# A change to a kernel

A Trainium2 kernel in raw Bass. Each change is traced through the code before it is run; then its result is given, and at the end why.

## The inputs

The reference program's inputs, by name, type and shape:

~~~text
dense_ctx: float32 [512, 16]
ids: int32 [512, 32]
tbl_0: float32 [1000, 64]
tbl_1: float32 [1250, 64]
tbl_2: float32 [1250, 64]
tbl_3: float32 [1250, 64]
tbl_4: float32 [1000, 64]
tbl_5: float32 [1250, 64]
tbl_6: float32 [125000, 64]
tbl_7: float32 [12500, 64]
tbl_8: float32 [1250, 64]
tbl_9: float32 [1000, 64]
tbl_10: float32 [12500, 64]
tbl_11: float32 [1250, 64]
tbl_12: float32 [1000, 64]
tbl_13: float32 [1000, 64]
tbl_14: float32 [1250, 64]
tbl_15: float32 [1250, 64]
tbl_16: float32 [1000, 64]
tbl_17: float32 [1250, 64]
tbl_18: float32 [1250, 64]
tbl_19: float32 [1250, 64]
tbl_20: float32 [1250, 64]
tbl_21: float32 [1000, 64]
tbl_22: float32 [1250, 64]
tbl_23: float32 [125000, 64]
tbl_24: float32 [12500, 64]
tbl_25: float32 [125000, 64]
tbl_26: float32 [1250, 64]
tbl_27: float32 [1000, 64]
tbl_28: float32 [1250, 64]
tbl_29: float32 [1250, 64]
tbl_30: float32 [1250, 64]
tbl_31: float32 [1250, 64]
W_top1: float32 [512, 512]
b_top1: float32 [512]
W_top2: float32 [512, 256]
b_top2: float32 [256]
W_top3: float32 [256, 1]
L0_rec_kernel: float32 [64, 496, 64]
~~~

## The kernel

This version passes the check below.

~~~python
from contextlib import ExitStack
import numpy as np
import concourse.bass as bass
from concourse import mybir
ALU = mybir.AluOpType
ACT = mybir.ActivationFunctionType
F32 = mybir.dt.float32
F32R = mybir.dt.float32r
I32 = mybir.dt.int32
B, F, E = 512, 32, 64
D1, D2, DENSE = 512, 256, 16
P = 128
BT = B // P
NC = F // 2
NPAIR = F * (F - 1) // 2
ZT = (NPAIR + DENSE) // P
CHUNK_UNITS = 4
CHUNK_BLOCKS = 2 * CHUNK_UNITS
CHUNK = CHUNK_BLOCKS * P
K_SLOTS = 3
SLOTS = 3
PROD_SLOTS = 6
SPLIT_SLOTS = 2
X_SLOTS = 6
SEL_AT = 31
def pair_index(i, j):
    return i * (2 * F - i - 1) // 2 + j - i - 1
def make_blocks():
    blocks = []
    for j in range(2, F):
        blocks += [(a, j) for a in range(j // 2)]
        if j % 4 == 3:
            blocks += [(j // 2 - 1, j - 2), (j // 2, j)]
    return [block for n in range(0, len(blocks), 2) for block in sorted(blocks[n:n + 2])]
def block_pairs(a, j):
    return [(i, j) for i in (2 * a, 2 * a + 1) if i < j]
def place_rows(blocks):
    room = [[32] * 4 for _ in range(ZT)]
    room[ZT - 1][3] -= DENSE
    tile, odd, places, rows = 0, None, [], np.full(NPAIR + DENSE, -1, np.int64)
    for a, j in blocks:
        pairs = block_pairs(a, j)
        if not any(room[tile]):
            tile += 1
        quad = int(np.argmax(room[tile])) if len(pairs) == 2 or odd is None else odd
        if len(pairs) == 1:
            odd = quad if odd is None else None
        full = 32 - (DENSE if (tile, quad) == (ZT - 1, 3) else 0)
        at = full - room[tile][quad]
        room[tile][quad] -= len(pairs)
        assert room[tile][quad] >= 0
        for k, (i, j) in enumerate(pairs):
            rows[tile * P + 32 * quad + at + k] = pair_index(i, j)
        places.append((tile, quad, at, at == 0, room[tile][quad] == 0))
    rows[rows < 0] = NPAIR + np.arange(DENSE)
    return places, rows
BLOCKS = make_blocks()
PLACES, Z_ROWS = place_rows(BLOCKS)
NU = len(BLOCKS) // 2
N_CHUNKS = NU // CHUNK_UNITS
Z_CLOSES = [max(n for n, p in enumerate(PLACES) if p[0] == t) for t in range(ZT)]
Z_SIGNALS = sorted(set(Z_CLOSES) | set(range(3, 2 * NU, 4)))
Z_ROWS_LAST = P - DENSE
ALONE_UNTIL = 12
GROUPS = [(f,) for f in range(1, ALONE_UNTIL)] + [(f, f + 1) for f in range(ALONE_UNTIL, F, 2)]
def group_of(f):
    return next(g for g, fields in enumerate(GROUPS) if f in fields)
def z_signal(block):
    return 1 + sum(n < block for n in Z_SIGNALS)
def make_steps():
    lat, first, row = 0.2, 5.0, 1.06
    unit_t, sum_t, turn_t, mult_t, klo_t, khi_t, pool_t = 0.88, 1.0, 0.43, 1.2, 1.15, 1.05, 2.4
    arrive = [first + row * BT * (f + 1) for f in range(F)]
    pool_free = arrive[-1]
    pe = act = dve = pool = 0.0
    steps, on_pool = [], []
    split_end, hl_turned, hl_out, xt_out, klo_end = [], [], [], [], []
    unit_end, mult_end, sums_end, slot_free = [], [], [], []
    hl_of = {f: g for g, fields in enumerate(GROUPS) for f in fields}
    def split(g):
        nonlocal act, dve
        free = hl_turned[g - SPLIT_SLOTS] if g >= SPLIT_SLOTS else 0.0
        act = max(act, arrive[GROUPS[g][-1]], free + lat) + 0.2 + 0.21 * len(GROUPS[g])
        dve = max(dve, act + lat) + 0.1 + 0.27 * len(GROUPS[g])
        split_end.append(dve)
        steps.append(("split", g))
    def ksplit(m):
        nonlocal act, dve, pool
        free = unit_end[CHUNK_UNITS * (m - K_SLOTS + 1) - 1] if m >= K_SLOTS else 0.0
        act = max(act, free + lat, 6.0 + 3 * m) + khi_t
        if act > pool_free:
            pool = max(pool, act + lat) + pool_t
            klo_end.append(pool)
            on_pool.append(m)
        else:
            dve = max(dve, act + lat) + klo_t
            klo_end.append(dve)
        steps.append(("ksplit", m))
    def slot():
        return slot_free[-SLOTS] + lat if len(slot_free) >= SLOTS else 0.0
    for m in range(K_SLOTS):
        ksplit(m)
    while len(sums_end) < NU // 2 - 1:
        options = []
        g, c, u, v = len(hl_out), len(xt_out), len(unit_end), len(sums_end)
        if g < len(split_end):
            options.append((max(pe, split_end[g] + lat, slot()), 0, "hl"))
        if c < NC:
            at = max(arrive[2 * c + 1], xt_out[-1] + lat if c else 0.0)
            options.append((max(pe, at), 1, "xt"))
        if u < NU:
            pair = BLOCKS[2 * u:2 * u + 2]
            groups = [hl_of[j] for _, j in pair]
            enough = u < PROD_SLOTS or len(sums_end) > (u - PROD_SLOTS) // 2
            if max(groups) < g and max(a for a, _ in pair) < c and enough:
                at = max(hl_out[k] for k in groups) + lat
                options.append((max(pe, at, slot(), klo_end[u // CHUNK_UNITS] + lat), 2, "unit"))
        if 2 * v + 2 <= u and v < NU // 2 - 1:
            options.append((max(pe, mult_end[2 * v + 1] + lat), 3, "sum"))
        soon = min(options)[0] if options else 1e9
        if len(split_end) < len(GROUPS):
            g = len(split_end)
            if arrive[GROUPS[g][-1]] <= soon and (g < SPLIT_SLOTS or g - SPLIT_SLOTS < len(hl_turned)):
                split(g)
                continue
        at, _, what = min(options)
        if what == "hl":
            g = len(hl_out)
            pe = at + turn_t * len(GROUPS[g])
            hl_turned.append(pe)
            act = max(act, pe + lat) + 0.15 + 0.43 * len(GROUPS[g])
            hl_out.append(act)
            slot_free.append(act)
            steps.append(("hl", g))
        if what == "xt":
            pe = at + turn_t
            act = max(act, pe + lat) + 0.58
            xt_out.append(act)
            steps.append(("xt", len(xt_out) - 1))
        if what == "unit":
            pe = at + unit_t
            unit_end.append(pe)
            dve = max(dve, pe + lat, xt_out[max(a for a, _ in pair)] + lat) + mult_t
            mult_end.append(dve)
            slot_free.append(dve)
            steps.append(("unit", u))
            m = (u + 1) // CHUNK_UNITS + K_SLOTS - 1
            if (u + 1) % CHUNK_UNITS == 0 and m < N_CHUNKS:
                ksplit(m)
        if what == "sum":
            pe = at + sum_t
            sums_end.append(pe)
            steps.append(("sum", v))
            for t in range(ZT - 1):
                if 4 * v <= Z_CLOSES[t] < 4 * v + 4:
                    act = max(act, pe + lat) + 0.6
                    pe = max(pe, act + lat)
    return steps, on_pool[0]
STEPS, POOL_FIRST = make_steps()
SLOT_USERS = [step for step in STEPS if step[0] in ("hl", "unit")]
SLOT_OF = {step: n % SLOTS for n, step in enumerate(SLOT_USERS)}
LAST_SLOT = SLOT_OF["unit", NU - 1]
TOWER_SLOTS = [(LAST_SLOT + 1) % SLOTS, (LAST_SLOT + 2) % SLOTS]
def selectors():
    s = np.zeros((P, 2, 64), np.float32)
    s[:E, :, SEL_AT] = 1
    s[E:, 0, SEL_AT + 1] = 1
    return s
def build(nc, ids, tables, kblocks, dense_t, w1, b1, w2, b2, w3, ident, sel, y):
    with ExitStack() as ctx:
        def sb(name, shape, dt=F32):
            return ctx.enter_context(nc.sbuf_tensor(name, shape, dt))
        def sem(name):
            return ctx.enter_context(nc.semaphore(name))
        ids_sb = sb("ids_sb", [P, F, BT], I32)
        ident_sb = sb("ident_sb", [P, P])
        sel_sb = sb("sel_sb", [P, 2, 64])
        x_nat = sb("x_nat", [P, X_SLOTS, BT, 2, E])
        x_parts = sb("x_parts", [P, SPLIT_SLOTS, BT, 2, 2, E], F32R)
        x_t = sb("x_t", [P, NC, B])
        x_hl = sb("x_hl", [P, F, B], F32R)
        k_raw = sb("k_raw", [P, K_SLOTS, CHUNK])
        k_hi = sb("k_hi", [P, K_SLOTS, CHUNK], F32R)
        k_lo = sb("k_lo", [P, K_SLOTS, CHUNK], F32R)
        prod = sb("prod", [P, PROD_SLOTS, 2, B])
        z_t = sb("z_t", [P, ZT, B])
        w1_sb = sb("w1_sb", [P, ZT, D1])
        w2_sb = sb("w2_sb", [P, D1 // P, D2])
        w3_sb = sb("w3_sb", [P, D2 // P])
        b1_sb = sb("b1_sb", [P, D1 // P])
        b2_sb = sb("b2_sb", [P, D2 // P])
        h1_t = k_raw[:, 0:2, :].rearrange("p s (n b) -> p (s n) b", b=B)
        h2_t = k_raw[:, 2, :].rearrange("p (n b) -> p n b", b=B)
        y_sb = sb("y_sb", [1, B])
        t_ps = ctx.enter_context(nc.psum_tensor("t_ps", [P, 2 * SLOTS, B], F32))
        z_ps = ctx.enter_context(nc.psum_tensor("z_ps", [P, B], F32))
        turn_ps = ctx.enter_context(nc.psum_tensor("turn_ps", [P, BT, P], F32))
        def h1_ps(n):
            return t_ps[:, 2 * TOWER_SLOTS[n // 2] + n % 2, :]
        def h2_ps(n):
            return t_ps[:, 2 * LAST_SLOT + n, :]
        ids_in = sem("ids_in")
        consts_in = sem("consts_in")
        tower_in = sem("tower_in")
        dense_in = sem("dense_in")
        gathered = [sem(f"gathered{f}") for f in range(F)]
        k_in = [sem(f"k_in{s}") for s in range(K_SLOTS)]
        x_hi_done = sem("x_hi_done")
        x_lo_done = sem("x_lo_done")
        hl_turned = sem("hl_turned")
        hl_out = sem("hl_out")
        xt_turned = sem("xt_turned")
        xt_out = sem("xt_out")
        k_hi_done = sem("k_hi_done")
        k_lo_dve = sem("k_lo_dve")
        k_lo_pool = sem("k_lo_pool")
        units_done = sem("units_done")
        prod_done = sem("prod_done")
        z_summed = sem("z_summed")
        z_out = sem("z_out")
        h1_ps_done = sem("h1_ps_done")
        h1_act = sem("h1_act")
        h1_dve = sem("h1_dve")
        h2_ps_done = sem("h2_ps_done")
        h2_act = sem("h2_act")
        h2_dve = sem("h2_dve")
        y_ps_done = sem("y_ps_done")
        y_done = sem("y_done")
        y_stored = sem("y_stored")
        block = ctx.enter_context(nc.Block())
        def wait_k_lo(eng, m):
            if m < POOL_FIRST:
                eng.wait_ge(k_lo_dve, m + 1)
            else:
                eng.wait_ge(k_lo_pool, m - POOL_FIRST + 1)
        def parts_of(g):
            first, n = GROUPS[g][0], len(GROUPS[g])
            parts = x_parts[:, g % SPLIT_SLOTS, :, 0:n, :, :]
            rows = x_nat[:, (first // 2) % X_SLOTS, :, first % 2:first % 2 + n, :]
            return parts, rows
        @block.sync
        def _(sp):
            sp.dma_start(ids_sb[:, :, :], ids).then_inc(ids_in, 16)
            sp.dma_start(ident_sb[:, :], ident).then_inc(consts_in, 16)
            sp.dma_start(sel_sb[:, :, :], sel).then_inc(consts_in, 16)
            for m in range(N_CHUNKS):
                s = m % K_SLOTS
                if m >= K_SLOTS:
                    wait_k_lo(sp, m - K_SLOTS)
                for half in range(2):
                    sp.dma_start(k_raw[half * E:(half + 1) * E, s, :],
                                 kblocks[:, m * CHUNK:(m + 1) * CHUNK]).then_inc(k_in[s], 16)
                if m == 2 * K_SLOTS:
                    sp.dma_start(w1_sb[:, :, :], w1).then_inc(tower_in, 16)
                    sp.dma_start(w2_sb[:, :, :], w2).then_inc(tower_in, 16)
                    sp.dma_start(w3_sb[:, :], w3).then_inc(tower_in, 16)
                    sp.dma_start(b1_sb[:, :], b1).then_inc(tower_in, 16)
                    sp.dma_start(b2_sb[:, :], b2).then_inc(tower_in, 16)
                    sp.dma_start(z_t[P - DENSE:P, ZT - 1, :], dense_t).then_inc(dense_in, 16)
            sp.wait_ge(y_done, 1)
            sp.dma_start(y, y_sb[:, :]).then_inc(y_stored, 16)
            sp.wait_ge(y_stored, 16)
        @block.gpsimd
        def _(pool):
            pool.wait_ge(ids_in, 16)
            for f in range(F):
                c = f // 2
                if f % 2 == 0 and c >= X_SLOTS:
                    old = 2 * (c - X_SLOTS) + 1
                    pool.wait_ge(x_lo_done, 1 + group_of(old))
                    pool.wait_ge(xt_turned, c - X_SLOTS + 1)
                for bt in range(BT):
                    pool.indirect_dma_start(
                        x_nat[:, c % X_SLOTS, bt, f % 2, :], None, tables[f],
                        bass.IndirectOffsetOnAxis(ap=ids_sb[:, f, bt:bt + 1], axis=0),
                    ).then_inc(gathered[f], 16)
            for m in range(POOL_FIRST, N_CHUNKS):
                s = m % K_SLOTS
                pool.wait_ge(k_hi_done, m + 1)
                pool.wait_ge(units_done, CHUNK_UNITS * (m - K_SLOTS + 1))
                nc.gpsimd.tensor_tensor(k_lo[:, s, :], k_raw[:, s, :], k_hi[:, s, :].bitcast(F32),
                                        ALU.subtract).then_inc(k_lo_pool, 1)
        @block.scalar
        def _(act):
            for what, n in STEPS:
                if what == "ksplit":
                    s = n % K_SLOTS
                    act.wait_ge(k_in[s], 32 * (n // K_SLOTS + 1))
                    if n >= K_SLOTS:
                        act.wait_ge(units_done, CHUNK_UNITS * (n - K_SLOTS + 1))
                    nc.scalar.activation(k_hi[:, s, :], k_raw[:, s, :], ACT.Copy).then_inc(k_hi_done, 1)
                if what == "split":
                    for f in GROUPS[n]:
                        act.wait_ge(gathered[f], 16 * BT)
                    if n >= SPLIT_SLOTS:
                        act.wait_ge(hl_turned, n - SPLIT_SLOTS + 1)
                    parts, rows = parts_of(n)
                    nc.scalar.activation(parts[:, :, :, 0, :], rows, ACT.Copy).then_inc(x_hi_done, 1)
                if what == "hl":
                    first, size, s = GROUPS[n][0], len(GROUPS[n]), SLOT_OF[what, n]
                    act.wait_ge(hl_turned, n + 1)
                    nc.scalar.activation(x_hl[:, first:first + size, :], t_ps[:, 2 * s:2 * s + size, :],
                                         ACT.Copy).then_inc(hl_out, 1)
                if what == "xt":
                    act.wait_ge(xt_turned, n + 1)
                    nc.scalar.activation(x_t[:, n, :], turn_ps[:, :, :].rearrange("p t b -> p (t b)"),
                                         ACT.Copy).then_inc(xt_out, 1)
                if what == "sum":
                    for t in range(ZT - 1):
                        if 4 * n <= Z_CLOSES[t] < 4 * n + 4:
                            act.wait_ge(z_summed, z_signal(Z_CLOSES[t]))
                            nc.scalar.activation(z_t[:, t, :], z_ps[:, :], ACT.Copy).then_inc(z_out, 1)
            act.wait_ge(z_summed, z_signal(Z_CLOSES[ZT - 1]))
            nc.scalar.activation(z_t[0:Z_ROWS_LAST, ZT - 1, :], z_ps[0:Z_ROWS_LAST, :],
                                 ACT.Copy).then_inc(z_out, 1)
            for n in range(0, D1 // P, 2):
                act.wait_ge(h1_ps_done, n + 1)
                act.wait_ge(tower_in, 16 * 5)
                nc.scalar.activation(h1_t[:, n, :], h1_ps(n), ACT.Relu,
                                     bias=b1_sb[:, n:n + 1]).then_inc(h1_act, 1)
            act.wait_ge(h2_ps_done, 1)
            nc.scalar.activation(h2_t[:, 0, :], h2_ps(0), ACT.Relu,
                                 bias=b2_sb[:, 0:1]).then_inc(h2_act, 1)
        @block.vector
        def _(dve):
            for what, n in STEPS:
                if what == "split":
                    dve.wait_ge(x_hi_done, n + 1)
                    parts, rows = parts_of(n)
                    nc.vector.tensor_tensor(parts[:, :, :, 1, :], rows, parts[:, :, :, 0, :].bitcast(F32),
                                            ALU.subtract).then_inc(x_lo_done, 1)
                if what == "ksplit" and n < POOL_FIRST:
                    s = n % K_SLOTS
                    dve.wait_ge(k_hi_done, n + 1)
                    if n >= K_SLOTS:
                        dve.wait_ge(units_done, CHUNK_UNITS * (n - K_SLOTS + 1))
                    nc.vector.tensor_tensor(k_lo[:, s, :], k_raw[:, s, :], k_hi[:, s, :].bitcast(F32),
                                            ALU.subtract).then_inc(k_lo_dve, 1)
                if what == "unit":
                    s, a, a2 = SLOT_OF[what, n], BLOCKS[2 * n][0], BLOCKS[2 * n + 1][0]
                    if a == a2:
                        by = x_t[:, a:a + 1, :].to_broadcast([P, 2, B])
                    else:
                        by = x_t[:, a:a2 + 1:a2 - a, :]
                    dve.wait_ge(units_done, n + 1)
                    dve.wait_ge(xt_out, max(a, a2) + 1)
                    if n >= PROD_SLOTS:
                        dve.wait_ge(z_summed, z_signal(2 * (n - PROD_SLOTS) + 1))
                    nc.vector.tensor_tensor(prod[:, n % PROD_SLOTS, :, :], t_ps[:, 2 * s:2 * s + 2, :],
                                            by, ALU.mult).then_inc(prod_done, 1)
            for k, n in enumerate(range(1, D1 // P, 2)):
                dve.wait_ge(h1_ps_done, n + 1)
                dve.wait_ge(tower_in, 16 * 5)
                nc.vector.tensor_scalar(h1_t[:, n, :], h1_ps(n), b1_sb[:, n:n + 1], 0.0,
                                        ALU.add, ALU.max).then_inc(h1_dve, 1)
            dve.wait_ge(h2_ps_done, 2)
            nc.vector.tensor_scalar(h2_t[:, 1, :], h2_ps(1), b2_sb[:, 1:2], 0.0,
                                    ALU.add, ALU.max).then_inc(h2_dve, 1)
            dve.wait_ge(y_ps_done, 1)
            nc.vector.tensor_copy(y_sb[:, :], z_ps[0:1, :]).then_inc(y_done, 1)
        @block.tensor
        def _(pe):
            def wait_slot(step):
                use = SLOT_USERS.index(step)
                if use >= SLOTS:
                    what, n = SLOT_USERS[use - SLOTS]
                    if what == "hl":
                        pe.wait_ge(hl_out, n + 1)
                    else:
                        pe.wait_ge(prod_done, n + 1)
                return SLOT_OF[step]
            def turn_hl(g):
                s = wait_slot(("hl", g))
                pe.wait_ge(x_lo_done, g + 1)
                parts, _ = parts_of(g)
                for k in range(len(GROUPS[g])):
                    for bt in range(BT):
                        last = nc.tensor.transpose(
                            t_ps[:, 2 * s + k, bt * P:(bt + 1) * P],
                            parts[:, bt, k, :, :].bitcast(F32).rearrange("p h e -> p (h e)"), ident_sb[:, :])
                last.then_inc(hl_turned, 1)
            def turn_xt(c):
                for f in (2 * c, 2 * c + 1):
                    pe.wait_ge(gathered[f], 16 * BT)
                if c:
                    pe.wait_ge(xt_out, c)
                for bt in range(BT):
                    last = nc.tensor.transpose(turn_ps[:, bt, :],
                                               x_nat[:, c % X_SLOTS, bt, :, :].rearrange("p a e -> p (a e)"),
                                               ident_sb[:, :])
                last.then_inc(xt_turned, 1)
            def products(u):
                s = wait_slot(("unit", u))
                m = u // CHUNK_UNITS
                if u % CHUNK_UNITS == 0:
                    wait_k_lo(pe, m)
                for q in range(2):
                    at = ((2 * u + q) % CHUNK_BLOCKS) * P
                    j = BLOCKS[2 * u + q][1]
                    pe.wait_ge(hl_out, group_of(j) + 1)
                    for k, part in enumerate((k_hi, k_lo)):
                        last = nc.tensor.matmul(t_ps[:, 2 * s + q, :], part[:, m % K_SLOTS, at:at + P],
                                                x_hl[:, j, :], start=(k == 0), stop=(k == 1))
                last.then_inc(units_done, 1)
            def sums(v):
                pe.wait_ge(prod_done, 2 * v + 2)
                for n in range(4 * v, 4 * v + 4):
                    tile, quad, at, first, final = PLACES[n]
                    lone = int(len(block_pairs(*BLOCKS[n])) == 1)
                    if tile and n == Z_CLOSES[tile - 1] + 1:
                        pe.wait_ge(z_out, tile)
                    last = nc.tensor.matmul(z_ps[32 * quad:32 * quad + 32, :],
                                            sel_sb[:, lone, SEL_AT - at:SEL_AT - at + 32],
                                            prod[:, (n // 2) % PROD_SLOTS, n % 2, :],
                                            start=first, stop=final)
                    if n in Z_SIGNALS:
                        last.then_inc(z_summed, 1)
            def tower1(t):
                pe.wait_ge(z_out, t + 1)
                for n in range(D1 // P):
                    last = nc.tensor.matmul(h1_ps(n), w1_sb[:, t, n * P:(n + 1) * P], z_t[:, t, :],
                                            start=(t == 0), stop=(t == ZT - 1))
                    if t == ZT - 1:
                        last.then_inc(h1_ps_done, 1)
            pe.wait_ge(consts_in, 32)
            for what, n in STEPS:
                if what == "hl":
                    turn_hl(n)
                if what == "xt":
                    turn_xt(n)
                if what == "unit":
                    products(n)
                if what == "sum":
                    sums(n)
            pe.wait_ge(tower_in, 16 * 5)
            pe.wait_ge(dense_in, 16)
            pe.wait_ge(prod_done, NU - 1)
            for t in range(ZT - 1):
                tower1(t)
            sums(NU // 2 - 1)
            tower1(ZT - 1)
            for t in range(D1 // P):
                if t % 2 == 0:
                    pe.wait_ge(h1_act, t // 2 + 1)
                else:
                    pe.wait_ge(h1_dve, t // 2 + 1)
                for n in range(D2 // P):
                    last = nc.tensor.matmul(h2_ps(n), w2_sb[:, t, n * P:(n + 1) * P],
                                            h1_t[:, t, :], start=(t == 0), stop=(t == D1 // P - 1))
                    if t == D1 // P - 1:
                        last.then_inc(h2_ps_done, 1)
            pe.wait_ge(h2_act, 1)
            nc.tensor.matmul(z_ps[0:1, :], w3_sb[:, 0:1], h2_t[:, 0, :], start=True, stop=False)
            pe.wait_ge(h2_dve, 1)
            nc.tensor.matmul(z_ps[0:1, :], w3_sb[:, 1:2], h2_t[:, 1, :], start=False,
                             stop=True).then_inc(y_ps_done, 1)
def lay_out(inputs):
    f32 = np.float32
    k = np.asarray(inputs["L0_rec_kernel"])
    blocks = np.zeros((E, 2 * NU, 2, E), f32)
    for n in range(2 * NU):
        for h, (i, j) in enumerate(block_pairs(*BLOCKS[n])):
            blocks[:, n, h, :] = k[:, pair_index(i, j), :]
    rows = lambda w, t: np.ascontiguousarray(w.reshape(t, P, -1).transpose(1, 0, 2))
    out = {
        "ids": np.ascontiguousarray(np.asarray(inputs["ids"]).reshape(BT, P, F).transpose(1, 2, 0)),
        "kblocks": blocks.reshape(E, 2 * NU * P),
        "dense_t": np.ascontiguousarray(np.asarray(inputs["dense_ctx"]).T),
        "w1": rows(np.asarray(inputs["W_top1"])[Z_ROWS], ZT),
        "b1": np.ascontiguousarray(np.asarray(inputs["b_top1"]).reshape(D1 // P, P).T),
        "w2": rows(np.asarray(inputs["W_top2"]), D1 // P),
        "b2": np.ascontiguousarray(np.asarray(inputs["b_top2"]).reshape(D2 // P, P).T),
        "w3": np.ascontiguousarray(np.asarray(inputs["W_top3"]).reshape(D2 // P, P).T),
        "ident": np.eye(P, dtype=f32),
        "sel": selectors(),
    }
    for f in range(F):
        out[f"tbl_{f}"] = np.ascontiguousarray(inputs[f"tbl_{f}"])
    return out
def kernel(**inputs):
    import concourse.bacc as bacc
    from concourse.bass_utils import run_bass_kernel_spmd
    arrays = lay_out(inputs)
    nc = bacc.Bacc("TRN2", target_bir_lowering=False, num_devices=1)
    ap = {name: nc.dram_tensor(name, a.shape, mybir.dt.from_np(a.dtype), kind="ExternalInput").ap()
          for name, a in arrays.items()}
    y = nc.dram_tensor("y", (1, B), F32, kind="ExternalOutput").ap()
    build(nc, ap["ids"], [ap[f"tbl_{f}"] for f in range(F)], ap["kblocks"], ap["dense_t"], ap["w1"],
          ap["b1"], ap["w2"], ap["b2"], ap["w3"], ap["ident"], ap["sel"], y)
    result = run_bass_kernel_spmd(nc, [arrays], core_ids=[0])
    return result.results[0]["y"].reshape(B, 1)
~~~

## The check

Each version is built for the chip and then run in the instruction-level simulator with its race detector on. The run must end, and the outputs must be finite and agree with the reference within bounds. A version can fail by a data race, a semaphore race, a deadlock, NaN or inf, wrong values, a read of memory that it has not written, or a refusal by the build. The simulator fills memory that was never written with NaN and refuses most reads of bytes that still belong to an earlier tile.

## Change 1, to the kernel above

~~~diff
--- before.py
+++ after.py
@@ -21,6 +21,7 @@
 SLOTS = 3
 PROD_SLOTS = 6
 SPLIT_SLOTS = 2
+MOVE_SLOTS = 2
 X_SLOTS = 6
 SEL_AT = 31
 def pair_index(i, j):
@@ -61,34 +62,36 @@
 Z_CLOSES = [max(n for n, p in enumerate(PLACES) if p[0] == t) for t in range(ZT)]
 Z_SIGNALS = sorted(set(Z_CLOSES) | set(range(3, 2 * NU, 4)))
 Z_ROWS_LAST = P - DENSE
-ALONE_UNTIL = 12
-GROUPS = [(f,) for f in range(1, ALONE_UNTIL)] + [(f, f + 1) for f in range(ALONE_UNTIL, F, 2)]
-def group_of(f):
-    return next(g for g, fields in enumerate(GROUPS) if f in fields)
+TURNED = range(1, 12)
+MOVED = range(TURNED.stop // 2, NC)
 def z_signal(block):
     return 1 + sum(n < block for n in Z_SIGNALS)
+POOL_HELPS, POOL_EVERY = 75.0, 2
 def make_steps():
-    lat, first, row = 0.2, 5.0, 1.06
+    lat, row, arrival = 0.2, 1.06, 2.0
     unit_t, sum_t, turn_t, mult_t, klo_t, khi_t, pool_t = 0.88, 1.0, 0.43, 1.2, 1.15, 1.05, 2.4
-    arrive = [first + row * BT * (f + 1) for f in range(F)]
-    pool_free = arrive[-1]
-    pe = act = dve = pool = 0.0
+    pe = act = dve = 0.0
+    pool = 3.5
     steps, on_pool = [], []
-    split_end, hl_turned, hl_out, xt_out, klo_end = [], [], [], [], []
+    arrive, split_end, hl_turned, xt_out, xt_turned, klo_end = [], [], [], [], [], []
     unit_end, mult_end, sums_end, slot_free = [], [], [], []
-    hl_of = {f: g for g, fields in enumerate(GROUPS) for f in fields}
-    def split(g):
-        nonlocal act, dve
-        free = hl_turned[g - SPLIT_SLOTS] if g >= SPLIT_SLOTS else 0.0
-        act = max(act, arrive[GROUPS[g][-1]], free + lat) + 0.2 + 0.21 * len(GROUPS[g])
-        dve = max(dve, act + lat) + 0.1 + 0.27 * len(GROUPS[g])
-        split_end.append(dve)
-        steps.append(("split", g))
+    x_ready = {}
+    def gather():
+        nonlocal pool
+        f = len(arrive)
+        if f % 2 == 0 and f // 2 >= X_SLOTS:
+            pool = max(pool, xt_turned[f // 2 - X_SLOTS])
+        pool += row * BT
+        arrive.append(pool + arrival)
+        steps.append(("gather", f))
+    def can_gather():
+        c = len(arrive) // 2
+        return len(arrive) < F and (c < X_SLOTS or c - X_SLOTS < len(xt_turned))
     def ksplit(m):
         nonlocal act, dve, pool
         free = unit_end[CHUNK_UNITS * (m - K_SLOTS + 1) - 1] if m >= K_SLOTS else 0.0
         act = max(act, free + lat, 6.0 + 3 * m) + khi_t
-        if act > pool_free:
+        if len(arrive) == F or (act > POOL_HELPS and m % POOL_EVERY == 0):
             pool = max(pool, act + lat) + pool_t
             klo_end.append(pool)
             on_pool.append(m)
@@ -102,41 +105,52 @@
         ksplit(m)
     while len(sums_end) < NU // 2 - 1:
         options = []
-        g, c, u, v = len(hl_out), len(xt_out), len(unit_end), len(sums_end)
-        if g < len(split_end):
-            options.append((max(pe, split_end[g] + lat, slot()), 0, "hl"))
-        if c < NC:
+        f, c, u, v = len(hl_turned) + 1, len(xt_out), len(unit_end), len(sums_end)
+        if f <= len(split_end):
+            options.append((max(pe, split_end[f - 1] + lat, slot()), 0, "hl"))
+        if c < NC and 2 * c + 1 < len(arrive):
             at = max(arrive[2 * c + 1], xt_out[-1] + lat if c else 0.0)
             options.append((max(pe, at), 1, "xt"))
         if u < NU:
             pair = BLOCKS[2 * u:2 * u + 2]
-            groups = [hl_of[j] for _, j in pair]
             enough = u < PROD_SLOTS or len(sums_end) > (u - PROD_SLOTS) // 2
-            if max(groups) < g and max(a for a, _ in pair) < c and enough:
-                at = max(hl_out[k] for k in groups) + lat
+            if all(j in x_ready for _, j in pair) and max(a for a, _ in pair) < c and enough:
+                at = max(x_ready[j] for _, j in pair) + lat
                 options.append((max(pe, at, slot(), klo_end[u // CHUNK_UNITS] + lat), 2, "unit"))
         if 2 * v + 2 <= u and v < NU // 2 - 1:
             options.append((max(pe, mult_end[2 * v + 1] + lat), 3, "sum"))
         soon = min(options)[0] if options else 1e9
-        if len(split_end) < len(GROUPS):
-            g = len(split_end)
-            if arrive[GROUPS[g][-1]] <= soon and (g < SPLIT_SLOTS or g - SPLIT_SLOTS < len(hl_turned)):
-                split(g)
-                continue
+        if can_gather() and pool < soon + 1.0:
+            gather()
+            continue
+        f = len(split_end) + 1
+        if f in TURNED and f < len(arrive) and arrive[f] <= soon and f - 1 - SPLIT_SLOTS < len(hl_turned):
+            free = hl_turned[f - 1 - SPLIT_SLOTS] if f > SPLIT_SLOTS else 0.0
+            act = max(act, arrive[f], free + lat) + 0.41
+            dve = max(dve, act + lat) + 0.37
+            split_end.append(dve)
+            steps.append(("split", f))
+            continue
         at, _, what = min(options)
         if what == "hl":
-            g = len(hl_out)
-            pe = at + turn_t * len(GROUPS[g])
+            f = len(hl_turned) + 1
+            pe = at + turn_t
             hl_turned.append(pe)
-            act = max(act, pe + lat) + 0.15 + 0.43 * len(GROUPS[g])
-            hl_out.append(act)
+            act = max(act, pe + lat) + 0.58
+            x_ready[f] = act
             slot_free.append(act)
-            steps.append(("hl", g))
+            steps.append(("hl", f))
         if what == "xt":
             pe = at + turn_t
             act = max(act, pe + lat) + 0.58
+            xt_turned.append(pe)
             xt_out.append(act)
-            steps.append(("xt", len(xt_out) - 1))
+            steps.append(("xt", c))
+            if c in MOVED:
+                act += lat + 0.6
+                dve = max(dve, act + lat) + 0.65
+                x_ready[2 * c] = x_ready[2 * c + 1] = dve + 3.0
+                steps.append(("move", c))
         if what == "unit":
             pe = at + unit_t
             unit_end.append(pe)
@@ -151,16 +165,17 @@
             pe = at + sum_t
             sums_end.append(pe)
             steps.append(("sum", v))
-            for t in range(ZT - 1):
-                if 4 * v <= Z_CLOSES[t] < 4 * v + 4:
-                    act = max(act, pe + lat) + 0.6
-                    pe = max(pe, act + lat)
-    return steps, on_pool[0]
-STEPS, POOL_FIRST = make_steps()
+            if any(4 * v <= z < 4 * v + 4 for z in Z_CLOSES[:ZT - 2]):
+                act = max(act, pe + lat) + 0.6
+                pe = max(pe, act + lat)
+    print('PLAN', pe)
+    return steps, on_pool
+STEPS, POOL_CHUNKS = make_steps()
 SLOT_USERS = [step for step in STEPS if step[0] in ("hl", "unit")]
 SLOT_OF = {step: n % SLOTS for n, step in enumerate(SLOT_USERS)}
 LAST_SLOT = SLOT_OF["unit", NU - 1]
 TOWER_SLOTS = [(LAST_SLOT + 1) % SLOTS, (LAST_SLOT + 2) % SLOTS]
+TURN_BANK_TILE = ZT - 1
 def selectors():
     s = np.zeros((P, 2, 64), np.float32)
     s[:E, :, SEL_AT] = 1
@@ -176,9 +191,11 @@
         ident_sb = sb("ident_sb", [P, P])
         sel_sb = sb("sel_sb", [P, 2, 64])
         x_nat = sb("x_nat", [P, X_SLOTS, BT, 2, E])
-        x_parts = sb("x_parts", [P, SPLIT_SLOTS, BT, 2, 2, E], F32R)
+        x_parts = sb("x_parts", [P, SPLIT_SLOTS, BT, 2, E], F32R)
         x_t = sb("x_t", [P, NC, B])
         x_hl = sb("x_hl", [P, F, B], F32R)
+        move_hi = sb("move_hi", [P, MOVE_SLOTS, B], F32R)
+        move_lo = sb("move_lo", [P, MOVE_SLOTS, B], F32R)
         k_raw = sb("k_raw", [P, K_SLOTS, CHUNK])
         k_hi = sb("k_hi", [P, K_SLOTS, CHUNK], F32R)
         k_lo = sb("k_lo", [P, K_SLOTS, CHUNK], F32R)
@@ -211,6 +228,9 @@
         hl_out = sem("hl_out")
         xt_turned = sem("xt_turned")
         xt_out = sem("xt_out")
+        move_hi_done = sem("move_hi_done")
+        move_lo_done = sem("move_lo_done")
+        moved = [sem(f"moved{s}") for s in range(MOVE_SLOTS)]
         k_hi_done = sem("k_hi_done")
         k_lo_dve = sem("k_lo_dve")
         k_lo_pool = sem("k_lo_pool")
@@ -229,57 +249,75 @@
         y_stored = sem("y_stored")
         block = ctx.enter_context(nc.Block())
         def wait_k_lo(eng, m):
-            if m < POOL_FIRST:
-                eng.wait_ge(k_lo_dve, m + 1)
+            if m in POOL_CHUNKS:
+                eng.wait_ge(k_lo_pool, POOL_CHUNKS.index(m) + 1)
             else:
-                eng.wait_ge(k_lo_pool, m - POOL_FIRST + 1)
-        def parts_of(g):
-            first, n = GROUPS[g][0], len(GROUPS[g])
-            parts = x_parts[:, g % SPLIT_SLOTS, :, 0:n, :, :]
-            rows = x_nat[:, (first // 2) % X_SLOTS, :, first % 2:first % 2 + n, :]
-            return parts, rows
+                eng.wait_ge(k_lo_dve, m + 1 - sum(k < m for k in POOL_CHUNKS))
+        def wait_moved(eng, c):
+            k = MOVED.index(c)
+            eng.wait_ge(moved[k % MOVE_SLOTS], 64 * (k // MOVE_SLOTS + 1))
+        def z_bank(t):
+            if t == TURN_BANK_TILE:
+                return turn_ps[:, :, :].rearrange("p t b -> p (t b)")
+            return z_ps[:, :]
         @block.sync
         def _(sp):
             sp.dma_start(ids_sb[:, :, :], ids).then_inc(ids_in, 16)
             sp.dma_start(ident_sb[:, :], ident).then_inc(consts_in, 16)
             sp.dma_start(sel_sb[:, :, :], sel).then_inc(consts_in, 16)
-            for m in range(N_CHUNKS):
+            def load_k(m):
                 s = m % K_SLOTS
                 if m >= K_SLOTS:
                     wait_k_lo(sp, m - K_SLOTS)
                 for half in range(2):
                     sp.dma_start(k_raw[half * E:(half + 1) * E, s, :],
                                  kblocks[:, m * CHUNK:(m + 1) * CHUNK]).then_inc(k_in[s], 16)
-                if m == 2 * K_SLOTS:
-                    sp.dma_start(w1_sb[:, :, :], w1).then_inc(tower_in, 16)
-                    sp.dma_start(w2_sb[:, :, :], w2).then_inc(tower_in, 16)
-                    sp.dma_start(w3_sb[:, :], w3).then_inc(tower_in, 16)
-                    sp.dma_start(b1_sb[:, :], b1).then_inc(tower_in, 16)
-                    sp.dma_start(b2_sb[:, :], b2).then_inc(tower_in, 16)
-                    sp.dma_start(z_t[P - DENSE:P, ZT - 1, :], dense_t).then_inc(dense_in, 16)
+            def load_tower():
+                sp.dma_start(w1_sb[:, :, :], w1).then_inc(tower_in, 16)
+                sp.dma_start(w2_sb[:, :, :], w2).then_inc(tower_in, 16)
+                sp.dma_start(w3_sb[:, :], w3).then_inc(tower_in, 16)
+                sp.dma_start(b1_sb[:, :], b1).then_inc(tower_in, 16)
+                sp.dma_start(b2_sb[:, :], b2).then_inc(tower_in, 16)
+                sp.dma_start(z_t[P - DENSE:P, ZT - 1, :], dense_t).then_inc(dense_in, 16)
+            for m in range(K_SLOTS):
+                load_k(m)
+            for what, n in STEPS:
+                if what == "ksplit" and n + K_SLOTS < N_CHUNKS:
+                    load_k(n + K_SLOTS)
+                if what == "ksplit" and n == 2 * K_SLOTS:
+                    load_tower()
+                if what == "move":
+                    s = MOVED.index(n) % MOVE_SLOTS
+                    sp.wait_ge(move_lo_done, MOVED.index(n) + 1)
+                    for parity in range(2):
+                        src = slice(parity * E, (parity + 1) * E)
+                        for dst, part in ((slice(0, E), move_hi), (slice(E, P), move_lo)):
+                            sp.dma_start(x_hl[dst, 2 * n + parity, :].bitcast(F32),
+                                         part[src, s, :].bitcast(F32)).then_inc(moved[s], 16)
             sp.wait_ge(y_done, 1)
             sp.dma_start(y, y_sb[:, :]).then_inc(y_stored, 16)
             sp.wait_ge(y_stored, 16)
         @block.gpsimd
         def _(pool):
             pool.wait_ge(ids_in, 16)
-            for f in range(F):
-                c = f // 2
-                if f % 2 == 0 and c >= X_SLOTS:
-                    old = 2 * (c - X_SLOTS) + 1
-                    pool.wait_ge(x_lo_done, 1 + group_of(old))
-                    pool.wait_ge(xt_turned, c - X_SLOTS + 1)
-                for bt in range(BT):
-                    pool.indirect_dma_start(
-                        x_nat[:, c % X_SLOTS, bt, f % 2, :], None, tables[f],
-                        bass.IndirectOffsetOnAxis(ap=ids_sb[:, f, bt:bt + 1], axis=0),
-                    ).then_inc(gathered[f], 16)
-            for m in range(POOL_FIRST, N_CHUNKS):
-                s = m % K_SLOTS
-                pool.wait_ge(k_hi_done, m + 1)
-                pool.wait_ge(units_done, CHUNK_UNITS * (m - K_SLOTS + 1))
-                nc.gpsimd.tensor_tensor(k_lo[:, s, :], k_raw[:, s, :], k_hi[:, s, :].bitcast(F32),
-                                        ALU.subtract).then_inc(k_lo_pool, 1)
+            for what, n in STEPS:
+                if what == "gather":
+                    f, c = n, n // 2
+                    if f % 2 == 0 and c >= X_SLOTS:
+                        pool.wait_ge(xt_turned, c - X_SLOTS + 1)
+                        if 2 * (c - X_SLOTS) + 1 in TURNED:
+                            pool.wait_ge(x_lo_done, 2 * (c - X_SLOTS) + 1)
+                    for bt in range(BT):
+                        pool.indirect_dma_start(
+                            x_nat[:, c % X_SLOTS, bt, f % 2, :], None, tables[f],
+                            bass.IndirectOffsetOnAxis(ap=ids_sb[:, f, bt:bt + 1], axis=0),
+                        ).then_inc(gathered[f], 16)
+                if what == "ksplit" and n in POOL_CHUNKS:
+                    s = n % K_SLOTS
+                    pool.wait_ge(k_hi_done, n + 1)
+                    pool.wait_ge(units_done, CHUNK_UNITS * (n - K_SLOTS + 1))
+                    nc.gpsimd.tensor_tensor(k_lo[:, s, :], k_raw[:, s, :], k_hi[:, s, :].bitcast(F32),
+                                            ALU.subtract).then_inc(k_lo_pool, 1)
         @block.scalar
         def _(act):
             for what, n in STEPS:
@@ -290,28 +328,33 @@
                         act.wait_ge(units_done, CHUNK_UNITS * (n - K_SLOTS + 1))
                     nc.scalar.activation(k_hi[:, s, :], k_raw[:, s, :], ACT.Copy).then_inc(k_hi_done, 1)
                 if what == "split":
-                    for f in GROUPS[n]:
-                        act.wait_ge(gathered[f], 16 * BT)
-                    if n >= SPLIT_SLOTS:
-                        act.wait_ge(hl_turned, n - SPLIT_SLOTS + 1)
-                    parts, rows = parts_of(n)
-                    nc.scalar.activation(parts[:, :, :, 0, :], rows, ACT.Copy).then_inc(x_hi_done, 1)
+                    act.wait_ge(gathered[n], 16 * BT)
+                    if n > SPLIT_SLOTS:
+                        act.wait_ge(hl_turned, n - SPLIT_SLOTS)
+                    nc.scalar.activation(x_parts[:, n % SPLIT_SLOTS, :, 0, :],
+                                         x_nat[:, (n // 2) % X_SLOTS, :, n % 2, :],
+                                         ACT.Copy).then_inc(x_hi_done, 1)
                 if what == "hl":
-                    first, size, s = GROUPS[n][0], len(GROUPS[n]), SLOT_OF[what, n]
-                    act.wait_ge(hl_turned, n + 1)
-                    nc.scalar.activation(x_hl[:, first:first + size, :], t_ps[:, 2 * s:2 * s + size, :],
+                    act.wait_ge(hl_turned, n)
+                    nc.scalar.activation(x_hl[:, n, :], t_ps[:, 2 * SLOT_OF[what, n], :],
                                          ACT.Copy).then_inc(hl_out, 1)
                 if what == "xt":
                     act.wait_ge(xt_turned, n + 1)
                     nc.scalar.activation(x_t[:, n, :], turn_ps[:, :, :].rearrange("p t b -> p (t b)"),
                                          ACT.Copy).then_inc(xt_out, 1)
+                if what == "move":
+                    act.wait_ge(xt_out, n + 1)
+                    if n - MOVE_SLOTS in MOVED:
+                        wait_moved(act, n - MOVE_SLOTS)
+                    nc.scalar.activation(move_hi[:, MOVED.index(n) % MOVE_SLOTS, :], x_t[:, n, :],
+                                         ACT.Copy).then_inc(move_hi_done, 1)
                 if what == "sum":
                     for t in range(ZT - 1):
                         if 4 * n <= Z_CLOSES[t] < 4 * n + 4:
                             act.wait_ge(z_summed, z_signal(Z_CLOSES[t]))
-                            nc.scalar.activation(z_t[:, t, :], z_ps[:, :], ACT.Copy).then_inc(z_out, 1)
+                            nc.scalar.activation(z_t[:, t, :], z_bank(t), ACT.Copy).then_inc(z_out, 1)
             act.wait_ge(z_summed, z_signal(Z_CLOSES[ZT - 1]))
-            nc.scalar.activation(z_t[0:Z_ROWS_LAST, ZT - 1, :], z_ps[0:Z_ROWS_LAST, :],
+            nc.scalar.activation(z_t[0:Z_ROWS_LAST, ZT - 1, :], z_bank(ZT - 1)[0:Z_ROWS_LAST, :],
                                  ACT.Copy).then_inc(z_out, 1)
             for n in range(0, D1 // P, 2):
                 act.wait_ge(h1_ps_done, n + 1)
@@ -325,11 +368,17 @@
         def _(dve):
             for what, n in STEPS:
                 if what == "split":
-                    dve.wait_ge(x_hi_done, n + 1)
-                    parts, rows = parts_of(n)
-                    nc.vector.tensor_tensor(parts[:, :, :, 1, :], rows, parts[:, :, :, 0, :].bitcast(F32),
+                    dve.wait_ge(x_hi_done, n)
+                    parts = x_parts[:, n % SPLIT_SLOTS, :, :, :]
+                    nc.vector.tensor_tensor(parts[:, :, 1, :], x_nat[:, (n // 2) % X_SLOTS, :, n % 2, :],
+                                            parts[:, :, 0, :].bitcast(F32),
                                             ALU.subtract).then_inc(x_lo_done, 1)
-                if what == "ksplit" and n < POOL_FIRST:
+                if what == "move":
+                    s = MOVED.index(n) % MOVE_SLOTS
+                    dve.wait_ge(move_hi_done, MOVED.index(n) + 1)
+                    nc.vector.tensor_tensor(move_lo[:, s, :], x_t[:, n, :], move_hi[:, s, :].bitcast(F32),
+                                            ALU.subtract).then_inc(move_lo_done, 1)
+                if what == "ksplit" and n not in POOL_CHUNKS:
                     s = n % K_SLOTS
                     dve.wait_ge(k_hi_done, n + 1)
                     if n >= K_SLOTS:
@@ -365,19 +414,17 @@
                 if use >= SLOTS:
                     what, n = SLOT_USERS[use - SLOTS]
                     if what == "hl":
-                        pe.wait_ge(hl_out, n + 1)
+                        pe.wait_ge(hl_out, n)
                     else:
                         pe.wait_ge(prod_done, n + 1)
                 return SLOT_OF[step]
-            def turn_hl(g):
-                s = wait_slot(("hl", g))
-                pe.wait_ge(x_lo_done, g + 1)
-                parts, _ = parts_of(g)
-                for k in range(len(GROUPS[g])):
-                    for bt in range(BT):
-                        last = nc.tensor.transpose(
-                            t_ps[:, 2 * s + k, bt * P:(bt + 1) * P],
-                            parts[:, bt, k, :, :].bitcast(F32).rearrange("p h e -> p (h e)"), ident_sb[:, :])
+            def turn_hl(f):
+                s = wait_slot(("hl", f))
+                pe.wait_ge(x_lo_done, f)
+                for bt in range(BT):
+                    part = x_parts[:, f % SPLIT_SLOTS, bt, :, :].bitcast(F32)
+                    last = nc.tensor.transpose(t_ps[:, 2 * s, bt * P:(bt + 1) * P],
+                                               part.rearrange("p h e -> p (h e)"), ident_sb[:, :])
                 last.then_inc(hl_turned, 1)
             def turn_xt(c):
                 for f in (2 * c, 2 * c + 1):
@@ -397,7 +444,10 @@
                 for q in range(2):
                     at = ((2 * u + q) % CHUNK_BLOCKS) * P
                     j = BLOCKS[2 * u + q][1]
-                    pe.wait_ge(hl_out, group_of(j) + 1)
+                    if j in TURNED:
+                        pe.wait_ge(hl_out, j)
+                    else:
+                        wait_moved(pe, j // 2)
                     for k, part in enumerate((k_hi, k_lo)):
                         last = nc.tensor.matmul(t_ps[:, 2 * s + q, :], part[:, m % K_SLOTS, at:at + P],
                                                 x_hl[:, j, :], start=(k == 0), stop=(k == 1))
@@ -407,9 +457,11 @@
                 for n in range(4 * v, 4 * v + 4):
                     tile, quad, at, first, final = PLACES[n]
                     lone = int(len(block_pairs(*BLOCKS[n])) == 1)
-                    if tile and n == Z_CLOSES[tile - 1] + 1:
+                    if tile == TURN_BANK_TILE and n == Z_CLOSES[tile - 1] + 1:
+                        pe.wait_ge(xt_out, NC)
+                    elif tile and n == Z_CLOSES[tile - 1] + 1:
                         pe.wait_ge(z_out, tile)
-                    last = nc.tensor.matmul(z_ps[32 * quad:32 * quad + 32, :],
+                    last = nc.tensor.matmul(z_bank(tile)[32 * quad:32 * quad + 32, :],
                                             sel_sb[:, lone, SEL_AT - at:SEL_AT - at + 32],
                                             prod[:, (n // 2) % PROD_SLOTS, n % 2, :],
                                             start=first, stop=final)
~~~

### Trace

1. Hunks in order.
- Constants: `MOVE_SLOTS = 2`; `GROUPS` is replaced by `TURNED` (fields 1..11) and `MOVED` (pairs 6..15, fields 12..31).
- `make_steps`: gathers and moves become steps; Pool chunks become the list `POOL_CHUNKS`; a `print` is added.
- Buffers: `x_parts` halves; `move_hi` and `move_lo` are new, as are `move_hi_done`, `move_lo_done` and `moved[0..1]`.
- `z_bank`: tile 3 accumulates in `turn_ps`.
- SP: `load_k`, `load_tower` and moves follow STEPS.
- GpSimd: gathers and k_lo interleave, with new x_nat release waits.
- ACT and DVE: one-field splits, single-bank `hl`, new `move`.
- PE: `turn_hl` per field, `wait_moved` in `products`, `xt_out >= NC` before tile 3.

2. Space. Old bytes per partition: ids, ident and sel 1536; x_nat 12288; x_parts 8192; x_t 32768; x_hl 65536; k buffers 36864; prod 24576; z_t 8192; w1 8192; w2 4096; w3 and biases 32; y 2048. That is 204320. x_parts drops to 4096 and the move buffers add 2*2*2048 = 8192, giving 208416. The usable size is about 208 KiB; about 4,400 bytes remain, more than small padding takes. PSUM stays at 6+1+1 = 8 banks.

3. Turned fields. Split n uses slot n%2 and waits `hl_turned >= n - 2`. Field 3 reuses field 1's slot after count 1; field 11 waits for 9. DVE waits `x_hi_done >= n`, PE waits `x_lo_done >= f`, ACT waits `hl_turned >= n`, and products wait `hl_out >= j`. Fields are numbered from 1, so the counts match. Fields 1 and 2 have no earlier owner.

4. Do moved values have the right layout? `x_t[:, n, :]` holds field 2n on partitions 0-63 and 2n+1 on 64-127. For parity 1, `src` is 64..127; hi goes to x_hl partitions 0-63 and lo to 64-127 of field 2n+1. Turned fields have the same hi/lo stacking, and both halves of `k_raw` hold the same kernel rows. The product is unchanged.

5. Is the DMA legal? A cast needs SWDGE, and the Trainium skill's DMA page says a float32r source is read as float32, so a float32r destination would cast. Here both ends carry `.bitcast(F32)`: plain float32 to float32 from SP. The bytes were already rounded by ACT and DVE writing F32R. Whether a builder check inspects the producer dtype of a float32r matmul operand is not shown by the printed lines.

6. `moved` counts. Each move adds 4*16 = 64. k=0 (pair 6): slot 0, target 64. k=1: slot 1, 64. k=2: slot 0, 128. k=9 (pair 15): slot 1, 64*5 = 320. Can k=2 fill the count for k=0? Its DMAs wait `move_lo_done >= 3`, DVE waits `move_hi_done >= 3`, and ACT first runs `wait_moved(act, n - MOVE_SLOTS)`, which needs the full 64. One move at a time is in flight per semaphore. That chain also guards rewriting move_hi and move_lo. x_t is ready through `act.wait_ge(xt_out, n + 1)`, and DVE inherits it through move_hi_done. Each x_hl field is written once.

7. x_nat release. Gather 12 (c=6) waits xt_turned 1 and x_lo_done 1, so field 1 has been split and field 0 is never split. Gather 22 (c=11) waits xt_turned 6 and x_lo_done 11. Gather 24 (c=12) waits only xt_turned 7, since field 13 is not split and its natural rows are read by PE alone. Gather 30 waits xt_turned 10.

8. Can that x_lo_done wait deadlock? `can_gather` tests only xt_turned. A cycle needs the split to lie behind work that needs the blocked gather. Each gather costs 4.24: gather 12 starts near 54, while split 1 is ready near 14; field 11 arrives near 56, while gather 22 starts near 97. Splits run once `arrive[f] <= soon` and a slot is free, and hl wins ties. The splits come first by a wide margin.

9. k chunks. NU = 128, so there are 32 chunks. SP loads 0,1,2, then `load_k(n + 3)` at step ksplit n, waiting for k_lo of n: chunk 3 after k_lo 0, chunk 31 at ksplit 28. k_lo follows k_hi, so both readers of k_raw are done. DVE's count is m+1 minus earlier Pool chunks; Pool's is its list index plus one. Each matches its increments. Slot rewrites wait units_done 4(n-2), which covers all units of chunk n-3. `load_tower` writes bytes nobody else holds at that time.

10. Cross-engine order. All five streams follow STEPS. PE unit waits (hl_out, moved, k_lo, slot) refer to steps that `x_ready`, `klo_end` and `slot_free` require earlier. Pool ksplit waits refer to earlier units. SP's move waits refer to the move on ACT and DVE in the same step. The loop reaches unit 127 before sum 62: its slot needs mult 124, while sum 62 needs mult 125, and units win ties. `SLOT_OF["unit", 127]` exists.

11. Tile 3 in `turn_ps`. There are 256 blocks; those through j=27 number 182+14 = 196 with 378 pairs. Three more full blocks make 384, so Z_CLOSES[2]=198 and tile 3 opens at block 199, inside sum 49. There PE runs `pe.wait_ge(xt_out, NC)`, that is 16. Question: does ("xt", 15) precede sum 49? If not, PE hangs on itself.

12. Gathers alone end near 3.5+135.7, arriving near 141. After 75, Pool loses 2.4 per two chunks, roughly 11 of PE time, which pushes field 31 to about 158. Pair 6 cannot be used before field 13 arrives near 65 plus about 6, so j=12 starts near 71. Blocks 36..195 are 80 units and 40 sums: 70+40, plus turns, about 115. Sum 49 is near 186. xt 15 wins ties over units, so it lands near 160. The margin is about 25, larger than the error of this estimate.

13. Bank contents. The last ACT read of turn_ps is xt 15, covered by xt_out 16. Tile 3's first matmul in each quadrant has `start=first`, clearing the bits that transposes left; the memory page gives the zero region as bank times written quadrants. ACT's z_ps read for tile 2 is in another bank. The final y matmul into z_ps follows tower1(2), which waited z_out 3. ACT reads rows 0:112 of `z_bank(3)` after z_signal(255). Tower slots still hold units 125 and 126, released by prod_done 127.

14. Weighing. No unordered access, short count or unwritten read was found. The riskiest new access is tile 3's write into `turn_ps`, closed by `pe.wait_ge(xt_out, NC)` with xt 15 planned earlier. The remaining uncertainty is the builder's view of an F32 DMA feeding float32r matmuls. The expectation is that the version runs to the end with matching values.

Verdict before the run: it passes the check (chance of passing: 80 in 100).

### Result

The version passed the check.

## Why change 1 passed

A near version deadlocked:

~~~text
DeadlockException: Deadlock detected!
simulate(): machine quiescent with 18 timeline(s) still parked — deadlock:
  Core 0: PE waits for ACT, ACT waits for PE.
  Core 0: PE is stuck at I-2327 (Matmult, kernel.py:464): xt_out (Sem144) is 13 and must be >= 16. ACT I-853 (Activation, kernel.py:342) would add 1, but comes 5 instructions after I-845, where ACT is stuck; 2 more instructions would add to it.
  Core 0: ACT is stuck at I-845 (Activation, kernel.py:328): units_done (Sem152) is 71 and must be >= 72. PE I-2336 (Matmult, kernel.py:451) would add 1, but comes 7 instructions after I-2327, where PE is stuck; 56 more instructions would add to it.
[cut]
~~~

From that version to this one (the hunks that bear on the fault; 6 others are left out):

~~~diff
--- before.py
+++ after.py
@@ -166,14 +166,15 @@
             sums_end.append(pe)
             steps.append(("sum", v))
-            if 4 * v <= Z_CLOSES[0] < 4 * v + 4:
+            if any(4 * v <= z < 4 * v + 4 for z in Z_CLOSES[:ZT - 2]):
                 act = max(act, pe + lat) + 0.6
                 pe = max(pe, act + lat)
-    return steps, on_pool[0]
-STEPS, POOL_FIRST = make_steps()
+    print('PLAN', pe)
+    return steps, on_pool
+STEPS, POOL_CHUNKS = make_steps()
 SLOT_USERS = [step for step in STEPS if step[0] in ("hl", "unit")]
 SLOT_OF = {step: n % SLOTS for n, step in enumerate(SLOT_USERS)}
 LAST_SLOT = SLOT_OF["unit", NU - 1]
 TOWER_SLOTS = [(LAST_SLOT + 1) % SLOTS, (LAST_SLOT + 2) % SLOTS]
-TURN_BANK_TILE = 2
+TURN_BANK_TILE = ZT - 1
 def selectors():
     s = np.zeros((P, 2, 64), np.float32)
@@ -460,6 +461,5 @@
                         pe.wait_ge(xt_out, NC)
                     elif tile and n == Z_CLOSES[tile - 1] + 1:
-                        before = tile - 2 if tile == TURN_BANK_TILE + 1 else tile - 1
-                        pe.wait_ge(z_out, before + 1)
+                        pe.wait_ge(z_out, tile)
                     last = nc.tensor.matmul(z_bank(tile)[32 * quad:32 * quad + 32, :],
                                             sel_sb[:, lone, SEL_AT - at:SEL_AT - at + 32],
~~~

The place most likely to break is tile 3's move into `turn_ps`. Its first matmul follows `pe.wait_ge(xt_out, NC)`, which needs 16, while PE itself issues the transposes that lead to `xt_out`. The rule, from the code and message: every turn feeding that count must precede the wait in STEPS.

`TURN_BANK_TILE = ZT - 1` keeps it right. Tile 2 closes at block 198, so the wait stands before block 199 in sum 49. Blocks 196 to 199 use j = 28, which needs move 14, so xt 0 to 14 are certainly earlier. Only xt 15 depends on planned times, and the completed run shows that it came first.

The near version had `TURN_BANK_TILE = 2`. Tile 1 closes at block 132 (252 pairs in 131 blocks, then two full blocks), so the wait stood before block 133 in sum 33. Those products need only field 23, hence xt 11. The message shows PE there with `xt_out` at 13 against 16. ACT is stuck at a ksplit needing `units_done` 72, with 71 done, and the missing xt copies come behind it. The units and xt turns they need are behind PE's wait. The other printed lines add tile 1's close to the planner's stall estimate, print the plan, return the Pool chunks as a list and simplify the `z_out` wait; the planner lines can also shift the order of STEPS, and six hunks are not printed. The message names none of them.

The trace in hindsight. Steps 11 and 12 decided it: they named `xt_out` 16 before block 199 as the self-hang risk, and the near run failed on the same `xt_out` wait, placed there before block 133. Recounting block 199, sum 49, 208416 bytes, the `moved` targets 64 to 320 and the gather waits agrees with the code. Step 12 rests on a guess: the delay to "about 158" and a margin "larger than the error of this estimate" were not derived from a run of the planner. It also missed the firmer bound that j = 28 forces xt 14 first, leaving one turn to timing. The result settles that order and, for this check, that these F32 DMAs from `move_hi` and `move_lo` to `x_hl` may feed float32r matmuls; a chip was not run.

To carry over. When a PSUM bank is handed from one use to another in a statically planned kernel, find the step where the new use's wait stands and check that every instruction feeding its count is earlier in each engine's stream, separating what dependencies force from what estimated times merely suggest.
